# A change to a kernel

A Trainium2 kernel in raw Bass. Each change is traced through the code before it is run; then its result is given, and at the end why.

## The inputs

From the reference program:

~~~python
kernel_name = 'mk_adaln_d1_jaxref_r4_bd4b18'
~~~

The reference program's inputs, by name, type and shape:

~~~text
L0_attn_x: float32 [8, 1024, 256]
L0_attn_A: float32 [256, 256]
L0_attn_B: float32 [256, 256]
L0_attn_C: float32 [256, 256]
L0_attn_gamma: float32 [256]
L0_attn_beta: float32 [256]
L0_ffn_wf: float32 [256, 256]
L0_ffn_uf: float32 [256, 256]
L0_ffn_bf: float32 [256]
L0_ffn_wi: float32 [256, 256]
L0_ffn_ui: float32 [256, 256]
L0_ffn_bi: float32 [256]
L0_ffn_wc: float32 [256, 256]
L0_ffn_uc: float32 [256, 256]
L0_ffn_bc: float32 [256]
L0_ffn_wo: float32 [256, 256]
L0_ffn_uo: float32 [256, 256]
L0_ffn_bo: float32 [256]
L0_ffn_in_c: float32 [256]
L0_c: float32 [8, 256]
L0_wmod: float32 [256, 1536]
~~~

## The kernel

This version passes the check below. Parts that the changes do not touch are left out, as marked.

~~~python
import concourse.bass as bass
from concourse import mybir
from contextlib import ExitStack
class At:
    def __init__(self, i, c):
        self.i, self.c = i, c
    def lin(self, k, c0=0):
        c = k * self.c + c0
        return c if isinstance(self.i, int) else self.i * (2 * k) + c
    def half(self, k, back, c0=0):
        c = k * ((self.c - back) // 2) + c0
        return c if isinstance(self.i, int) else self.i * k + c
def adaln_kernel(nc, x, A, B, C, gamma, beta, wf, uf, bf, wi, ui, bi, wc, uc, bc, wo, uo, bo, in_c, cond, wmod, out):
# ... lines 14 to 19 left out
    P = 128
    NB, S, D = x.shape
    K = P // NB
    L = S // K
    H = D // P
    SKIP = 16
    PAIRS = L // 2
    SP0 = SKIP // 2
    RP1 = PAIRS - SP0
    W = 2 * D
    EPS = 1e-5
    TOL = 2.0 ** -18
    R1LAG = 5
    UNITS1 = PAIRS + 4
    EARLY = ["B", "A", "C"]
# ... lines 35 to 41 stand in the diff
    NT = L // TB
    HT = TB // 2
    POS = TB * K
    ML = 8
    XL = 10
    OL = XL + 9
    NU = NT * NB
    U0 = UNITS1 - RP1 - R1LAG
# ... lines 50 to 59 left out
    x_v = x.rearrange("b (k t) d -> (b k) (t d)", k=K)
    x_t = x.rearrange("b (k t) d -> b t k d", k=K)
    out_t = out.rearrange("b (k t) d -> b t k d", k=K)
# ... lines 63 to 67 left out
    with ctx:
        def sb(name, shape, dt=f32):
            return ctx.enter_context(nc.sbuf_tensor(name, shape, dt))
        def sem(name):
            return ctx.enter_context(nc.semaphore(name))
# ... lines 73 to 78 left out
        SPLIT = ["C", "wf", "wi", "wc", "uf", "ui", "uc", "wo"]
# ... lines 80 to 91 left out
        state = sb("state", [P, PAIRS * W])
        hsh = sb("hsh", [P, 2, H, NB, HT, K], f32r)
        hsl = sb("hsl", [P, 2, H, NB, HT, K], f32r)
        hs = sb("hs", [P, H, NB, 4, K])
# ... lines 96 to 111 left out
        pre = sb("pre", [P, D])
        h_skip = sb("h_skip", [P, D])
        h_end = sb("h_end", [P, D])
        stA = sb("stA", [P, 2, 2 * NB, 6])
        stB = sb("stB", [P, 2, 6])
        mvA = sb("mvA", [P, 2, 2])
# ... lines 118 to 122 left out
        ngA = sb("ngA", [P, 2])
# ... lines 124 to 133 left out
        mv, ve, rstd = mvA, veA, rstdA
        whi["B"], wlo["B"] = chi, clo
        ca1, sa = uvec[:, 0:D], uvec[:, D:W]
        hmT_hi, hmT_lo = (r[:, :, :, :].rearrange("p i m n -> p i (m n)") for r in (hi, lo))
        at = RAW * W
        raw = {n: state[:, at + i * W:at + (i + 1) * W].rearrange("p (m d) -> p m d", m=H) for i, n in enumerate(EARLY)}
        at += len(EARLY) * W
        for i, n in enumerate(LATE):
            raw[n] = wx[:, i, :].rearrange("p (m d) -> p m d", m=H)
        rows = wx[0:NB, len(LATE):len(LATE) + 2, :].rearrange("b i (j d) -> b (i j) d", j=2)
        shr = wx[0:NB, 0:2, :].rearrange("b i (j d) -> b (i j) d", j=2)[:, 0:3, :]
# ... lines 145 to 152 stand in the diff
        scT = state[:, at:at + H * NB].rearrange("p (k b) -> p k b", k=H)
# ... lines 154 to 159 stand in the diff
            "psR", "psC", "psT", "psF", "psI", "psG", "psW", "psO"))
        BANK = {"B": psI, "A": psG, "C": psI}
        LBANK = (psG, psI)
        q_ident = sem("q_ident")
        q_table = sem("q_table")
        q_w = {n: sem("q_w_" + n) for n in EARLY + LATE}
        q_wm = {n: sem("q_wm_" + n) for n in ("ca", "sa", "wm1", "wm2")}
        q_cond = sem("q_cond")
        q_bias = sem("q_bias")
# ... lines 169 to 181 left out
        q_colt = sem("q_colt")
# ... lines 183 to 202 left out
        a_park3 = [sem(f"a_park3_{i}") for i in range(3)]
        a_T = sem("a_T")
        a_hT = sem("a_hT")
        a_hl = sem("a_hl")
        a_sc = sem("a_sc")
        a_B = sem("a_B")
        a_xb = sem("a_xb")
        a_r = sem("a_r")
# ... lines 211 to 216 stand in the diff
        s_tG = [sem(f"s_tG{i}") for i in range(2)]
        s_h = [sem(f"s_hin{i}") for i in range(3)]
        s_r = sem("s_r")
        s_pre = sem("s_pre")
        s_tanh = sem("s_tanh")
        s_hsh = sem("s_hsh")
        s_hsl = sem("s_hsl")
        s_skip = sem("s_skip")
# ... lines 225 to 227 left out
        s_mvA = sem("s_mvA")
        s_veA = sem("s_veA")
        s_rA = sem("s_rA")
        s_ngA = sem("s_ngA")
        s_nA = sem("s_nA")
# ... lines 233 to 267 left out
        s_tL = sem("s_tL")
        s_oz = sem("s_oz")
        s_fin = sem("s_fin")
        s_out = sem("s_out")
        k_diff = sem("k_diff")
        k_sum = sem("k_sum")
        k_flag = sem("k_flag")
        s_apart = sem("s_apart")
# ... lines 276 to 282 stand in the diff
        of_end = [s_U, s_u, s_W, s_wx, s_ua, s_ot, s_ob, s_cl, s_Ul, s_uz, s_ub, s_oz, s_tL, s_fin, s_fp, *s_tG, k_flag, s_apart]
        r_over = sem("r_over")
# ... lines 285 to 291 stand in the diff
                if n < 2:
                    n = 0
                if n:
                    with eng.Fori(0, n) as i:
                        unit(At(i, a), a)
                        unit(At(i, a + 1), a + 1)
                for c in range(a + 2 * n, b):
                    unit(At(0, c), c)
        def pair1(v, ref, back):
            return v.lin(1, SP0 - back) if ref - back < RP1 else v.lin(1, -RP1 - back)
# ... lines 302 to 305 left out
        def row(p, off=0, n=W):
            return state[:, bass.ds(p * W + off, n)]
        def xb_of(t, m):
            return state[:, (t // 2) * W + m * D + (t % 2) * P:(t // 2) * W + m * D + (t % 2 + 1) * P]
        def pair_of(t, first):
            return t[:, :, :, first:first + 2, :].rearrange("p m b t k -> p m b (t k)")
        def by_chunk(t):
            return t.rearrange("p (b k) -> p b k", b=NB)
        def by_half(t):
            return t.rearrange("p (m b k) -> p m b k", m=H, b=NB)
        def tiles_of(n):
            b = n % NB
            return state[:, (n // NB) * HT * W:(n // NB + 1) * HT * W].rearrange("p (j b d) -> p j b d", j=2, b=NB)[:, :, b, :]
# ... lines 319 to 339 left out
        def rounds(eng, body, name):
            left = eng.alloc_register("rounds_" + name)
            eng.reg_mov(left, K)
            with eng.Fori(0, left) as r:
                body()
                eng.wait_ge(k_flag, 1)
                eng.reg_mov(left, eng.value_load(again[0:1, 0:1], min_val=0, max_val=K))
# ... lines 347 to 350 left out
        def _(sp):
            weights = dict(zip(("A", "B", "C", "wf", "wi", "wc", "uf", "ui", "uc", "wo", "uo"),
                               (A, B, C, wf, wi, wc, uf, ui, uc, wo, uo)))
            def load(what):
                if what == "cond":
                    sp.dma_start(cn, cond).then_inc(q_cond, 16)
                elif what == "ca":
                    sp.dma_start(wm[0][:, :, D:W], wmod_v[:, :, D:W]).then_inc(q_wm["ca"], 16)
                elif what == "sa":
                    sp.dma_start(wm[0][:, :, 0:D], wmod_v[:, :, 0:D]).then_inc(q_wm["sa"], 16)
                elif what in ("wm1", "wm2"):
                    j = int(what[2])
                    sp.dma_start(wm[j], wmod_v[:, :, j * W:(j + 1) * W]).then_inc(q_wm[what], 16)
                elif what[0] == "x":
                    i = int(what[1])
                    if i >= 6:
                        sp.wait_ge(a_tmp, 2 * (i - 5))
                    done = a_xp[i - 2] if 2 <= i < 6 else a_x[i % 2]
                    sp.dma_start(tile1(i), x_v[:, (SP0 + i) * W:(SP0 + i + 1) * W]).then_inc(done, 16)
                elif what == "bias":
                    for dst, src in ((bias[:, 0, :], bf), (bias[:, 1, :], bi), (bias[:, 2, :], bc), (c0[:, :], in_c)):
                        sp.dma_start(dst, src.rearrange("(m p) -> p m", p=P),
                                     allow_slow_non_contiguous=True).then_inc(q_bias, 16)
# ... lines 374 to 380 stand in the diff
            def unit1(v, ref):
                if has(ref, 8, PAIRS - 8):
                    sp.wait_ge(a_tmp, v.lin(2, -2))
                    p = pair1(v, ref, 0)
                    sp.dma_start(xin[:, ref % 2, :], x_v[:, bass.ds(p * W, W)]).then_inc(a_x[ref % 2], 16)
                if has(ref, 2, PAIRS):
                    sp.wait_ge(a_h, v.lin(2, -2))
                    p = pair1(v, ref, 2)
                    sp.dma_start(h_park[bass.ds(p * 2, 2), :, :].rearrange("t p d -> p t d"),
                                 two(htok(ref - 2))).then_inc(a_park3[(ref - 2) % 3] if ref - 2 < THREE else a_park[ref % 2], 16)
                for what in LOADS.get(ref, []):
# ... lines 392 to 432 left out
            def store(o):
                if o < LAST:
                    sp.wait_ge(s_fin, o + 1)
                elif o in ON_POOL:
# ... lines 437 to 442 left out
            def unit2(u):
# ... lines 444 to 451 left out
                for c, (_, _, _, at) in enumerate(CSEQ):
                    if c >= 5 and at == u + 2:
                        load_h(c)
                if has(u, ML + 1, NU - 2):
                    load_x(u - ML + 1)
                if u == XL:
                    sp.wait_ge(q_wobr, 1)
                    sp.dma_start(rows_d[:, 3, :], rows[:, 3, :]).then_inc(q_wobd, 16)
# ... lines 460 to 471 left out
            sp.reg_mov(left, K)
            with sp.Fori(0, left) as r:
                for what in FIRST:
                    load(what)
                walk(sp, RUNS1, unit1)
# ... lines 477 to 488 left out
                sp.reg_mov(left, sp.value_load(again[0:1, 0:1], min_val=0, max_val=K))
# ... lines 490 to 498 left out
        def _(pool):
            pool.memset(ident[:, :], 0.0).then_inc(q_ident, 1)
            pool.wait_ge(q_ident, 1)
            pool.affine_select(out=ident[:, :], in_=ident[:, :], compare_op=ALU.not_equal, fill=1.0, base=0,
                               pattern=[[-1, P]], channel_multiplier=1).then_inc(q_ident, 1)
            pool.memset(mhalf[:, :], -0.5).then_inc(q_ident, 1)
            pool.memset(ones[:, :], 1.0).then_inc(q_ident, 1)
            pool.memset(epst[:, :], EPS).then_inc(q_ident, 1)
            pool.memset(h_skip[:, :], 0.0).then_inc(q_ident, 1)
# ... lines 508 to 534 stand in the diff
                    pool.tensor_tensor(ve[:, :], mv[:, :, 1], epst[:, :], ALU.add).then_inc(a_ve, 1)
                    pool.wait_ge(a_ve, v.lin(1))
                    pool.tensor_tensor(rstd[:, :], ve[:, :], mhalf[:, :], ALU.pow).then_inc(a_rstd, 1)
                    if ref == 1:
                        pool.wait_ge(q_tab, 2)
                    for tt in range(2):
# ... lines 541 to 547 stand in the diff
            def low(p):
                pool.wait_ge(s_hsh, p + 1)
                j, t = p // 4 % 2, p % 4 * 2
                pool.tensor_tensor(pair_of(hsl[:, j], t), pair_of(hs, 2 * p % 4), pair_of(hsh[:, j], t).bitcast(f32),
                                   ALU.subtract).then_inc(s_hsl, 1)
            def xg_of(m):
                pool.wait_ge(s_x[m % 2], 32 * (m // 2 + 1))
                pool.wait_ge(s_tA[m % 2], 16 * (m // 2 + 1))
                xg = two(xin[:, m % 2, :])
                pool.tensor_tensor(xg, xg, both(tA[:, m % 2, D:W]), ALU.add).then_inc(s_xg, 1)
            def unit2(u):
                m, o = u - ML, u - OL
# ... lines 560 to 574 stand in the diff
                if has(o, 0, LAST):
                    pool.wait_ge(s_ot, o + 1)
# ... lines 577 to 582 stand in the diff
                if has(u, U0, PAIRS - U0) and u != ML:
                    if o >= 0:
                        pool.wait_ge(s_fin, o + 1)
                    elif norm:
                        pool.wait_ge(s_x1, m + 1)
                    low(u)
                if has(o + 1, 0, LAST):
                    if o >= 0:
# ... lines 591 to 594 left out
                    pool.tensor_tensor(t, t, uvec[:, :], ALU.add).then_inc(s_ua, 1)
                if norm:
                    pool.wait_ge(s_mvB, 2 * m + 2)
                    pool.tensor_tensor(veB[:, :], mvB[:, :, 1], epst[:, :], ALU.add).then_inc(s_veB, 1)
# ... lines 599 to 603 left out
                    pool.tensor_tensor(nmB[:, :], ngB[:, :], rstdB[:, :], ALU.mult).then_inc(s_nB, 1)
                if has(m, 1, NU - 2):
                    xg_of(m + 1)
            def last_outputs():
                pool.wait_ge(s_tL, 16 * 4)
                for i, o in enumerate(ON_POOL):
                    t = two(tanh_of(o))
                    pool.wait_ge(s_ot, LAST + TANHS.index(o) + 1)
                    pool.tensor_tensor(t, t, both(gb_of(o)), ALU.mult).then_inc(s_ob, 1)
                    pool.wait_ge(s_ob, LAST + i + 1)
                    pool.tensor_tensor(tiles_of(o), t, tiles_of(o), ALU.add).then_inc(s_fp, 1)
            def body():
                walk(pool, RUNS1, unit1)
# ... lines 617 to 621 left out
        def _(act):
# ... lines 623 to 625 left out
            def weight(name):
# ... lines 627 to 629 left out
                act.activation(dst[:, :, :], src, ACT.Copy).then_inc(q_whi, 1)
            def late(i):
                act.wait_ge(q_lT, i + 1)
                dst = whi[LATE[i]] if LATE[i] in whi else uoT
                act.activation(dst[:, :, :], LBANK[i % 2][:, :].rearrange("p (k d) -> p k d", k=H), ACT.Copy).then_inc(q_lhi, 1)
            def prepare():
                act.wait_ge(q_cond, 16)
                act.activation(csig, cn, ACT.Sigmoid).then_inc(q_sig, 1)
            def tanhs(v, tt):
# ... lines 639 to 644 stand in the diff
                if rec:
                    tanhs(v, 0)
                if ahead:
                    step(2 * p)
                if ref in LATE1:
                    late(LATE1[ref][0])
                if has(ref, 3, PAIRS):
                    act.wait_ge(a_T, v.lin(1, -2))
                    if ref >= 5:
                        act.wait_ge(a_B, v.lin(1, -4))
                    b = (ref - 3) % 2
# ... lines 656 to 661 stand in the diff
                if ref == 4:
                    act.wait_ge(q_mod, 4)
                    act.activation(mods[:, 2:4, :], psR[0:NB, :].rearrange("b (i d) -> b i d", i=2), ACT.Copy).then_inc(q_col, 1)
                if has(ref, 4, PAIRS):
                    act.wait_ge(a_B, v.lin(1, -3))
                    act.activation(row(pair1(v, ref, 4)), (psW, psO)[ref % 2][:, :], ACT.Copy).then_inc(a_xb, 1)
                if has(ref, 1, PAIRS):
                    act.wait_ge(a_rstd, v.lin(1))
                    for tt in range(2):
                        act.wait_ge(a_tmp, v.lin(2, tt - 1))
                        h = htok(ref - 1)[:, tt * D:(tt + 1) * D]
                        act.activation(h, h, ACT.Copy, scale=rstd[:, tt:tt + 1]).then_inc(a_sc, 1)
                if ref == 3:
                    act.wait_ge(q_mod, 3)
                    act.activation(mods[:, 0:2, :], psF[0:NB, :].rearrange("b (i d) -> b i d", i=2), ACT.Copy).then_inc(q_col, 1)
                if ref in (1, 3, 4):
                    weight({1: "B", 3: "A", 4: "C"}[ref])
# ... lines 679 to 684 stand in the diff
                    for m in range(H):
                        act.wait_ge(s_pre, 2 * t + m + 1)
                        act.activation(hs[:, m, :, t % 4, :], by_chunk(pre[:, m * P:(m + 1) * P]), ACT.Tanh).then_inc(s_tanh, 1)
                else:
                    act.wait_ge(s_pre, 2 * t + 2)
                    act.activation(hs[:, :, :, t % 4, :], by_half(pre[:, :]), ACT.Tanh).then_inc(s_tanh, H)
            def high(p):
                act.wait_ge(s_tanh, 4 * p + 4)
                if p >= 8:
                    act.wait_ge(s_C, projected(p // 8 - 1, p // 4 % 2))
                j, t = p // 4 % 2, p % 4 * 2
                act.activation(pair_of(hsh[:, j], t), pair_of(hs, 2 * p % 4), ACT.Copy).then_inc(s_hsh, 1)
            def normal(dst, m, nm, rstd, done):
                for j in range(2):
                    act.activation(dst[:, j * D:(j + 1) * D], tiles_of(m)[:, j, :], ACT.Identity, bias=nm[:, j:j + 1],
                                   scale=rstd[:, j:j + 1]).then_inc(done, 1)
            def xn_of(m):
# ... lines 702 to 707 stand in the diff
                act.activation(ngB[:, :], mvB[:, :, 0], ACT.Copy, scale=-1.0).then_inc(s_ngB, 1)
            def hi_of(n):
                act.wait_ge(s_T, n + 1)
                if n == 0:
                    act.wait_ge(q_cb, 2)
                if n >= 2:
                    act.wait_ge(s_W, n - 1)
                for k in range(H):
                    act.activation(hi[:, n % 2, k, :], psT[:, k * POS:(k + 1) * POS], ACT.Copy,
                                   scale=cb1T[:, k, n % NB:n % NB + 1]).then_inc(s_hi, 1)
            def unit2(u):
                rec = has(u, U0, PAIRS - U0)
# ... lines 720 to 730 stand in the diff
                    act.wait_ge(s_c, n)
                    act.activation(chi[:, :, :], cst[:, :, :], ACT.Copy).then_inc(s_chi, 1)
                if has(o, 0, LAST):
                    act.wait_ge(s_ua, o + 1)
                    act.activation(wx[:, o % NWX, :], wx[:, o % NWX, :], ACT.Tanh).then_inc(s_ot, 1)
                if u == ML + 1:
# ... lines 737 to 745 stand in the diff
                if rec and u != ML + 1:
                    step(2 * u + 1)
                if u == ML:
                    for i, src in enumerate((psW[0:NB, :], psI[0:NB, 0:D])):
                        act.wait_ge(q_gb, 3 + i)
                        act.activation(shr[:, 2 * i:2 * i + 2 - i, :], src.rearrange("b (i d) -> b i d", d=D), ACT.Copy).then_inc(q_shr, 1)
                if has(n + 1, 1, NU - 1):
                    hi_of(n + 1)
                if rec and u != ML:
                    high(u)
                if has(n, NB, LAST) and n % NB == 0:
# ... lines 757 to 759 left out
                    act.activation(uvec[:, :], psO[:, :], ACT.Copy).then_inc(s_u, 1)
                if has(n, 0, NU):
# ... lines 762 to 765 left out
                    for i, (dst, src, fn, s) in enumerate(((psF[:, :], psF, ACT.Sigmoid, s_f), (psI[:, :], psI, ACT.Sigmoid, s_i),
                                                           (gg[:, :, :].rearrange("p m n -> p (m n)"), psG, ACT.Tanh, s_g))):
# ... lines 768 to 773 left out
            def last_outputs():
                act.wait_ge(s_ua, LAST)
                for j, src in enumerate((psF, psG)):
                    act.wait_ge(s_Ul, j + 1)
                    act.activation(uvec[:, j * D:(j + 1) * D], src[:, 0:D], ACT.Copy).then_inc(s_u, 1)
                for i, o in enumerate(TANHS):
# ... lines 780 to 785 left out
                    act.activation(tanh_of(o), src, ACT.Tanh).then_inc(s_ot, 1)
            def body():
                prepare()
                walk(act, RUNS1, unit1)
# ... lines 790 to 794 left out
        def _(dve):
# ... lines 796 to 798 left out
            def prepare():
                dve.wait_ge(q_sig, 1)
                dve.tensor_tensor(csig, cn, csig, ALU.mult).then_inc(q_silu, 1)
                dve.wait_ge(q_scTp, 1)
                dve.tensor_copy(scE, psR[:, 0:H * NB].rearrange("p (k b o) -> p k b o", k=H, o=1)
                                .broadcast_to([P, H, NB, K])).then_inc(q_scT, 1)
# ... lines 805 to 809 left out
                dve.tensor_scalar(ca1, psC[:, D:W], 1.0, None, ALU.add).then_inc(q_tab, 1)
# ... lines 811 to 815 left out
            def split_tables():
                dve.wait_ge(q_bias, 16 * 7)
# ... lines 818 to 832 left out
            def adds1(v, tt):
                p = v.lin(1, SP0 - R1LAG)
                for m in range(H):
                    dve.wait_ge(a_r, v.lin(4, -4 * R1LAG + 2 * tt + m + 1))
                    dve.tensor_tensor(pre[:, m * P:(m + 1) * P], (psR, psF)[m][:, 0:P], row(p, m * 2 * P + tt * P, P),
                                      ALU.add).then_inc(a_pre, 1)
            def unit1(v, ref):
                rec, norm, ahead = has(ref, R1LAG, RP1), has(ref, 1, PAIRS), ref >= RP1 + R1LAG
                p = ref - RP1 - R1LAG
# ... lines 842 to 852 left out
                if rec:
                    dve.wait_ge(a_xb, v.lin(1, 1 - R1LAG))
                    adds1(v, 0)
                if ahead:
                    if p == 0:
                        boundary()
                    dve.wait_ge(a_xb, RP1 + p + 1)
                    step(2 * p)
                if ref - 1 in LATE1:
                    late(LATE1[ref - 1][1])
                if norm:
# ... lines 864 to 877 left out
                    elif pair >= THREE:
                        dve.wait_ge(a_park[(ref - 1) % 2], v.half(16, 1, -8 * THREE))
                    for tt in range(2):
                        dve.wait_ge(a_mv, v.lin(2, tt - 1))
                        dve.scalar_tensor_tensor(halfw(dst, tt), halfw(src, tt), mv[:, tt, 0:1], ca1,
                                                 ALU.subtract, ALU.mult).then_inc(a_tmp, 1)
# ... lines 884 to 886 left out
                if rec:
                    adds1(v, 1)
                if ahead:
                    step(2 * p + 1)
                if ref in LATE1:
                    late(LATE1[ref][0])
                if has(ref, 3, PAIRS):
                    dve.wait_ge(a_hT, v.lin(1, -2))
                    b = (ref - 3) % 2
                    dve.tensor_tensor(hmT_lo[:, b, :], (psT, psC)[b][:, :], hmT_hi[:, b, :].bitcast(f32),
                                      ALU.subtract).then_inc(a_hl, 1)
                count(0)
                count(1)
                if ref == 2:
                    weight_low(0, "B")
                if ref == 5:
                    weight_low(1, "C")
                if ref == 9:
                    dve.wait_ge(q_rowT, 1)
                    dve.tensor_scalar(cb1T[:, :, :], psG[:, 0:H * NB].rearrange("p (m b) -> p m b", m=H), 1.0, None, ALU.add).then_inc(q_cb, 1)
                    dve.tensor_copy(sbT[:, :, :], psG[:, H * NB:2 * H * NB].rearrange("p (m b) -> p m b", m=H)).then_inc(q_cb, 1)
# ... lines 908 to 916 stand in the diff
                    for m in range(H):
                        dve.wait_ge(s_r, 2 * t + m + 1)
                        dve.tensor_tensor(pre[:, m * P:(m + 1) * P], (psR, psF)[m][:, 0:P], xb[:, m, :], ALU.add).then_inc(s_pre, 1)
                else:
                    dve.wait_ge(s_r, 2 * t + 2)
                    dve.tensor_tensor(pre[:, :].rearrange("p (m n) -> p m n", m=H),
                                      psR[:, 0:D].rearrange("p (m n) -> p m n", m=H), xb, ALU.add).then_inc(s_pre, H)
            def projected_tiles(c):
# ... lines 925 to 927 left out
                z = state[:, T * HT * W + (j * NB + b) * D:T * HT * W + (j * NB + b + 2) * D]
                dve.tensor_tensor(z, (psC, psO)[c % 2][:, :], hin[:, c % 3, :], ALU.add).then_inc(s_z, 1)
# ... lines 930 to 933 left out
            def mean_var(m):
                dve.wait_ge(s_stA, 2 * max(projected(m // NB, j, m % NB // 2 * 2) for j in range(2)))
                dve.wait_ge(s_nA, m)
                apart(dve)
                for j in range(2):
                    dve.bn_aggr(mvA[:, j, :], stA[:, m // NB % 2, 2 * (m % NB) + j, :]).then_inc(s_mvA, 1)
# ... lines 940 to 948 left out
                    dve.bn_aggr(mvB[:, j, :], stB[:, j, :]).then_inc(s_mvB, 1)
            def scaled_rows(m):
                dve.wait_ge(s_zg, m + 1)
                dve.tensor_tensor(tiles_of(m), two(zn[:, :]), two(xin[:, m % 2, :]), ALU.add).then_inc(s_x1, 1)
            def unit2(u):
                rec = has(u, U0, PAIRS - U0)
                m, n, o = u - ML, u - XL, u - OL
                here = [c for c in range(len(CSEQ)) if CSEQ[c][3] == u]
# ... lines 957 to 963 stand in the diff
                if n == NU:
                    last_state()
                elif has(n - 1, 0, NU):
                    dve.wait_ge(s_i, 2 * n)
                    dve.wait_ge(s_g, 2 * n)
                    i2 = psI[:, :].rearrange("p (m n) -> p m n", m=H)
                    dve.tensor_tensor(i2, i2, gg[:, :, :], ALU.mult).then_inc(s_ig, 1)
# ... lines 971 to 976 left out
                    dve.tensor_tensor(cst[:, :, :], i2, gf[:, :, :], ALU.add).then_inc(s_c, 1)
                if has(m, 1, NU - 1) and m % NB:
                    mean_var(m)
                if u == ML:
                    projected_tiles(here[1])
                elif here:
# ... lines 983 to 987 left out
                    dve.tensor_tensor(clo[:, :, :], cst[:, :, :], chi[:, :, :].bitcast(f32), ALU.subtract).then_inc(s_clo, 1)
                if rec:
                    step(2 * u + 1)
                if u == SP0 - 1:
                    dve.wait_ge(s_tanh, 4 * SP0)
                    dve.tensor_copy(by_half(h_skip[:, :]), hs[:, :, :, (SKIP - 1) % 4, :]).then_inc(s_skip, 1)
                    projected_tiles(here[1])
# ... lines 995 to 1000 stand in the diff
                    dve.tensor_tensor(rows[:, 3, :], psG[0:NB, 0:D], bo_b, ALU.add).then_inc(q_wobr, 1)
                if has(n + 1, 0, NU):
                    dve.wait_ge(s_hi, 2 * n + 4)
                    for k in range(H):
                        dve.scalar_tensor_tensor(lo[:, (n + 1) % 2, k, :], psT[:, k * POS:(k + 1) * POS],
                                                 cb1T[:, k, (n + 1) % NB:(n + 1) % NB + 1],
                                                 hi[:, (n + 1) % 2, k, :].bitcast(f32), ALU.mult, ALU.subtract).then_inc(s_lo, 1)
                if u == XL - 1:
                    dve.wait_ge(q_shc, 1)
                    dve.tensor_tensor(biasT[:, :, :, :], psI[:, D:D + 3 * H * NB].rearrange("p (n m b) -> p n m b", n=3, m=H),
                                      bias[:, :, :].rearrange("p n (m o) -> p n m o", o=1).broadcast_to([P, 3, H, NB]),
                                      ALU.add).then_inc(q_bias0, 1)
                if has(m, 1, NU - 1):
                    scaled_rows(m)
                if has(o, 0, LAST):
                    dve.wait_ge(s_ob, o + 1)
                    dve.tensor_tensor(tiles_of(o), two(wx[:, o % NWX, :]), tiles_of(o), ALU.add).then_inc(s_fin, 1)
                if has(m, 1, NU - 1):
                    row_stats(m)
                if has(n, 0, NU):
# ... lines 1021 to 1024 left out
                    dve.tensor_tensor(gf[:, :, :], psF[:, :].rearrange("p (m n) -> p m n", m=H), prev, ALU.mult).then_inc(s_fc, 1)
                    dve.wait_ge(s_W, n + 1)
                    dve.wait_ge(s_tW[n % 2], 16 * (n // 2 + 1))
                    dve.tensor_tensor(two(sum_of(n)), two(sum_of(n) if n >= HELD else psW[:, :]), both(tW[:, n % 2, :]), ALU.add).then_inc(s_wx, 1)
                if u == PAIRS + 8:
                    dve.wait_ge(s_hsl, PAIRS)
                    dve.tensor_tensor(by_half(pre[:, :]), hs[:, :, :, (L - 1) % 4, :], by_half(h_end[:, :]), ALU.subtract).then_inc(k_diff, 1)
                    dve.wait_ge(k_diff, 1)
                    near = hs[:, 0, 0:4, :, :].rearrange("p b t k -> p (b t k)")
                    dve.tensor_scalar(near, pre[:, :], -TOL, None, ALU.is_ge).then_inc(k_diff, 1)
                    dve.wait_ge(k_diff, 2)
                    dve.scalar_tensor_tensor(pre[:, :], pre[:, :], TOL, near, ALU.is_le, ALU.mult).then_inc(k_diff, 1)
                    dve.wait_ge(k_diff, 3)
                    dve.reduce_sum(cnt[:, :], pre[:, :], AX.X).then_inc(k_diff, 1)
                if u == PAIRS + 9:
                    dve.wait_ge(k_sum, 1)
                    dve.tensor_scalar(miss[:, :], psT[0:1, 0:1], P * D - 0.5, float(K), ALU.is_lt, ALU.mult).then_inc(k_diff, 1)
                    dve.wait_ge(k_diff, 5)
                    dve.tensor_copy(again[:, :], miss[:, :]).then_inc(k_flag, 1)
            def last_state():
                for m in range(H):
# ... lines 1046 to 1048 left out
                    dve.tensor_tensor(i2, i2, gg[:, m, :], ALU.mult).then_inc(s_ig, 1)
# ... lines 1050 to 1052 left out
                    dve.tensor_tensor(cst[:, m, :], i2, gf[:, m, :], ALU.add).then_inc(s_cl, 1)
            def last_outputs():
                for j in range(2):
                    dve.wait_ge(s_u, NT + j)
                    half = slice(j * D, (j + 1) * D)
                    for o in TANHS[0:4]:
                        last = dve.tensor_tensor(tanh_of(o)[:, half], uvec[:, half], sum_of(o)[:, half], ALU.add)
                        if j:
                            last.then_inc(s_uz, 1)
                dve.wait_ge(s_tL, 16 * 4)
                for i, o in enumerate(o for o in range(LAST, NU) if o not in ON_POOL):
                    t = two(tanh_of(o))
                    dve.wait_ge(s_ot, LAST + TANHS.index(o) + 1)
                    dve.tensor_tensor(t, t, both(gb_of(o)), ALU.mult).then_inc(s_oz, 1)
                    dve.wait_ge(s_oz, i + 1)
                    dve.tensor_tensor(tiles_of(o), t, tiles_of(o), ALU.add).then_inc(s_fin, 1)
# ... lines 1069 to 1074 stand in the diff
                    unit2(u)
                last_outputs()
            rounds(dve, body, "dve")
        @block.tensor
        def _(pe):
            pe.wait_ge(q_ident, 7)
            def table(what, ps, first):
                pe.wait_ge(q_wm[what], 16)
# ... lines 1083 to 1092 left out
            def batch_columns():
                pe.wait_ge(q_col, 2)
                pe.wait_ge(q_whi, 2)
                for i in range(2):
                    for m in range(H):
                        at = (i * H + m) * NB
                        last = pe.transpose(psG[:, at:at + NB], mods[:, 2 - i, m * P:(m + 1) * P], ident[0:NB, 0:NB])
# ... lines 1100 to 1112 left out
            def late(i):
                if i == 0:
                    pe.wait_ge(q_cb, 2)
                elif i == 1:
# ... lines 1117 to 1131 left out
            def recur1(v, tt, first):
                for k in range(H):
                    if not first:
                        pe.wait_ge(a_tanh, v.lin(4, -4 * R1LAG + 2 * tt - 1 + k))
                    for m in range(H):
                        if k == 0 and m == 1 and not first:
                            pe.wait_ge(a_pre, v.lin(4, -4 * R1LAG + 2 * tt))
                        ins = pe.matmul((psR, psF)[m][:, 0:P], AT[:, k, m * P:(m + 1) * P], hs[:, k, :, 1 - tt, :],
                                        start=(k == 0), stop=(k == H - 1), skip_group_check=True)
                        if k == H - 1:
                            ins.then_inc(a_r, 1)
            def unit1(v, ref):
                rec, ahead = has(ref, R1LAG, RP1), ref >= RP1 + R1LAG
                p = ref - RP1 - R1LAG
                if ahead:
                    step(2 * p)
                if ref in LATE1:
                    late(LATE1[ref][0])
# ... lines 1150 to 1156 stand in the diff
                    if not has(ref, back, PAIRS):
                        return
                    if first == 0:
                        if ref == back:
                            pe.wait_ge(q_whi, 1)
                            pe.wait_ge(q_wlo, 1)
                        elif ref > back + 1:
                            pe.wait_ge(a_xb, v.lin(1, -1 - back))
                        pe.wait_ge(a_hT, v.lin(1, 1 - back))
                        pe.wait_ge(a_hl, v.lin(1, 1 - back))
# ... lines 1167 to 1173 left out
                    if end == 3 * H * H:
                        last.then_inc(a_B, 1)
                times_b(4, 0, 8)
                if rec:
                    recur1(v, 1, False)
                if ahead:
                    step(2 * p + 1)
                times_b(4, 8, 3 * H * H)
                if has(ref, 2, PAIRS):
                    if ref >= 4:
                        pe.wait_ge(a_hT, v.lin(1, -3))
                        pe.wait_ge(a_hl, v.lin(1, -3))
# ... lines 1186 to 1195 left out
                    batch_rows(2)
                if ref == 4:
                    weight("C")
                if ref == 8:
                    batch_columns()
                if ref in LATE1:
                    late(LATE1[ref][1])
            def step(t):
# ... lines 1204 to 1210 stand in the diff
                        if separate and k == 0 and m == 1 and t > 0:
                            pe.wait_ge(s_pre, 2 * t)
                        ps = (psR, psF)[m][:, 0:P] if separate else psR[:, m * P:(m + 1) * P]
                        ins = pe.matmul(ps, AT[:, k, m * P:(m + 1) * P], hs[:, k, :, (t - 1) % 4, :],
                                        start=(k == 0 and (separate or m == 0)),
                                        stop=(k == H - 1 and (separate or m == H - 1)), skip_group_check=True)
                        if k == H - 1 and separate:
                            ins.then_inc(s_r, 1)
                if not separate:
                    ins.then_inc(s_r, H)
# ... lines 1221 to 1241 left out
            def split3(ps, name, xhi, xlo, start, stop, at=0, columns=POS):
                n = 0
                for m in range(H):
                    for k in range(H):
                        for w, xx in ((whi, xhi), (whi, xlo), (wlo, xhi)):
                            n += 1
                            last = pe.matmul(ps[:, at + m * columns:at + (m + 1) * columns],
# ... lines 1249 to 1281 left out
            def times_wo(n):
# ... lines 1283 to 1290 left out
                for j in range(2):
                    c = 0
                    for k in range(H):
                        for h, w in ((hi, whi), (hi, wlo), (lo, whi)):
                            c += 1
                            last = pe.matmul(ps[:, j * D:(j + 1) * D], h[:, n % 2, k, j * P:(j + 1) * P], w["wo"][:, k, :],
# ... lines 1297 to 1306 left out
            def shift_wo():
# ... lines 1308 to 1310 left out
                pe.wait_ge(a_xb, PAIRS)
                n = 0
                for k in range(H):
                    for s, w in ((sbT_hi, whi), (sbT_hi, wlo), (sbT_lo, whi)):
                        n += 1
                        last = pe.matmul(psG[0:NB, 0:D], s[:, k, :], w["wo"][:, k, :], start=(n == 1), stop=(n == 3 * H))
# ... lines 1317 to 1326 left out
            def shift_columns():
                pe.wait_ge(q_shr, 2)
                for i in range(3):
                    for m in range(H):
                        at = D + (i * H + m) * NB
                        last = pe.transpose(psI[:, at:at + NB], shr[:, i, m * P:(m + 1) * P], ident[0:NB, 0:NB])
                last.then_inc(q_shc, 1)
            def unit2(u):
                n = u - XL
                x, rec = has(n, 0, NU), has(u, U0, PAIRS - U0)
                here = [c for c in range(len(CSEQ)) if CSEQ[c][3] == u]
                if u == ML:
                    project(here[0])
                if rec:
                    step(2 * u)
                if u == ML:
                    project(here[1])
                    shift_row(1)
                elif here:
# ... lines 1346 to 1349 left out
                if rec:
                    step(2 * u + 1)
                if u == ML - 1:
# ... lines 1353 to 1355 left out
                if u == ML:
# ... lines 1357 to 1389 left out
            def body():
                prepare()
                walk(pe, RUNS1, unit1)
# ... lines 1393 to 1415 left out
~~~

## The check

Each version is built for the chip and then run in the instruction-level simulator with its race detector on. The run must end, and the outputs must be finite and agree with the reference within bounds. A version can fail by a data race, a semaphore race, a deadlock, NaN or inf, wrong values, a read of memory that it has not written, or a refusal by the build. The simulator fills memory that was never written with NaN and refuses most reads of bytes that still belong to an earlier tile.

## Change 1, to the kernel above

~~~diff
--- before.py
+++ after.py
@@ -35,7 +35,8 @@
     LATE = ["wf", "wi", "wc", "uf", "ui", "uc", "wo", "uo"]
     FIRST = ["cond", "ca", "x0", "sa", "B", "x1", "x2", "wm1", "A", "x3", "wm2", "x4", "C", "x5"]
     LOADS = {3: ["bias"], 4: ["x6"], 5: ["x7", "wf"], 6: ["wi"], 7: ["wc"], 8: ["uf"], 9: ["ui"], 10: ["uc"],
-             11: ["wo"], 12: ["uo"], 13: ["tabs"]}
+             11: ["wo"], 12: ["uo"], 26: ["tabs"]}
+    PEELED = 18
     RAW = 12
     THREE = 8
     TB = 16
@@ -145,8 +146,6 @@
         bo_b = wx[0:NB, len(LATE) + 2, 0:D]
         wm = [state[:, at + 2 * j * W:at + 2 * (j + 1) * W].rearrange("p (k n) -> p k n", k=H) for j in range(3)]
         at += 6 * W
-        gamma_b = state[0:NB, at:at + D]
-        beta_b = state[0:NB, at + D:at + 2 * D]
         cn = state[0:NB, at + W:at + W + D]
         csig = state[0:NB, at + W + D:at + 2 * W]
         at += 2 * W
@@ -154,6 +153,9 @@
         scE = state[:, at + D:at + D + H * P].rearrange("p (k b n) -> p k b n", k=H, b=NB)
         at += W
         mods, signs, sizes = (state[0:NB, at + i * 4 * D:at + (i + 1) * 4 * D].rearrange("b (i d) -> b i d", i=4) for i in range(3))
+        at += 12 * D
+        gamma_b = state[0:NB, at:at + D]
+        beta_b = state[0:NB, at + D:at + 2 * D]
         def bank(name):
             return ctx.enter_context(nc.psum_tensor(name, [P, 512], f32))
         psR, psC, psT, psF, psI, psG, psW, psO = (bank(n) for n in (
@@ -211,6 +213,7 @@
         a_pre = sem("a_pre")
         a_tanh = sem("a_tanh")
         a_end = sem("a_end")
+        a_start = sem("a_start")
         s_x = [sem(f"s_xin{i}") for i in range(2)]
         s_tA = [sem(f"s_tA{i}") for i in range(2)]
         s_tW = [sem(f"s_tW{i}") for i in range(2)]
@@ -276,7 +279,7 @@
         of_start = [*q_w.values(), *q_wm.values(), q_cond, q_bias, q_wT, q_whi, q_wlo, q_lT, q_lhi, q_llo, q_sig,
                     q_silu, q_scTp, q_scT, q_mod, q_tab, q_col, q_colt, q_rowT, q_cb, q_rows, q_sbc, q_wob, q_wobr, q_wobd, q_gb, q_shr, q_shc, q_bias0,
                     *a_x, *a_xp, a_stats, a_mv, a_ve, a_rstd, a_tmp, a_h, *a_park, *a_park3, a_T, a_hT,
-                    a_hl, a_sc, a_B, a_xb, a_r, a_pre, a_tanh, a_end]
+                    a_hl, a_sc, a_B, a_xb, a_r, a_pre, a_tanh, a_end, a_start]
         of_middle = [*s_x, *s_tA, *s_tW, *s_h, s_r, s_pre, s_tanh, s_hsh, s_hsl, s_skip, s_C, s_z, s_stA, s_mvA, s_veA, s_rA, s_ngA, s_nA,
                      s_zn, s_xg, s_zg, s_x1, s_stB, s_mvB, s_veB, s_rB, s_ngB, s_nB, s_xn, s_T, s_hi, s_lo, *s_gate,
                      s_f, s_i, s_g, s_fc, s_ig, s_c, s_chi, s_clo, k_diff, k_sum]
@@ -285,7 +288,7 @@
         r_next = sem("r_next")
         def ranges(cuts, end):
             return list(zip(cuts, cuts[1:] + [end]))
-        RUNS1 = ranges([*range(max(LOADS) + 2), *range(RP1, UNITS1)], UNITS1)
+        RUNS1 = ranges([*range(PEELED), *range(RP1, UNITS1)], UNITS1)
         def walk(eng, runs, unit):
             for a, b in runs:
                 n = (b - a) // 2
@@ -374,7 +377,7 @@
                     for dst, src in ((gamma_b, gamma), (beta_b, beta), (bo_b, bo)):
                         sp.dma_start(dst, src.rearrange("(o n) -> o n", o=1).broadcast_to([NB, D])).then_inc(q_bias, 16)
                 elif what == "tabs":
-                    sp.wait_ge(q_colt, 8)
+                    sp.wait_ge(q_colt, 12)
                     sp.dma_start(rows_d[:, 0:3, :], rows[:, 0:3, :]).then_inc(q_rows, 16)
                 else:
                     sp.dma_start(raw[what], weights[what].rearrange("(m p) d -> p m d", p=P)).then_inc(q_w[what], 16)
@@ -508,27 +511,26 @@
             pool.memset(c0z[:, :, :], 0.0).then_inc(q_ident, 1)
             pool.wait_ge(q_ident, 7)
             def tables(i):
-                given = mods[:, 0:4:3, :]
+                g = i % 2
+                given, sign, size = mods[:, 3 * g, :], signs[:, g, :], sizes[:, g, :]
                 if i == 0:
                     pool.wait_ge(q_col, 2)
-                    pool.tensor_scalar(signs[:, 0:2, :], given, 0.0, 2.0, ALU.is_ge, ALU.mult).then_inc(q_colt, 1)
-                elif i == 1:
-                    pool.wait_ge(q_colt, 1)
-                    pool.tensor_scalar(signs[:, 0:2, :], signs[:, 0:2, :], -1.0, None, ALU.add).then_inc(q_colt, 1)
-                elif i == 2:
-                    pool.wait_ge(q_colt, 2)
-                    pool.tensor_tensor(sizes[:, 0:2, :], signs[:, 0:2, :], given, ALU.mult).then_inc(q_colt, 1)
-                elif i == 3:
-                    pool.wait_ge(q_colt, 3)
-                    pool.tensor_scalar(sizes[:, 0:2, :], sizes[:, 0:2, :], 0.25, None, ALU.max).then_inc(q_colt, 1)
-                elif i == 4:
-                    pool.wait_ge(q_colt, 4)
-                    pool.tensor_tensor(sizes[:, 0, :], sizes[:, 0, :], signs[:, 0, :], ALU.mult).then_inc(q_colt, 1)
-                    pool.tensor_tensor(rows[:, 2, :], sizes[:, 1, :], signs[:, 1, :], ALU.mult).then_inc(q_colt, 1)
+                elif i == 10:
+                    pool.wait_ge(q_bias, 16 * 7)
+                if i >= 2:
+                    pool.wait_ge(q_colt, i - 1)
+                if i < 2:
+                    pool.tensor_scalar(sign, given, 0.0, 2.0, ALU.is_ge, ALU.mult).then_inc(q_colt, 1)
+                elif i < 4:
+                    pool.tensor_scalar(sign, sign, -1.0, None, ALU.add).then_inc(q_colt, 1)
+                elif i < 6:
+                    pool.tensor_tensor(size, sign, given, ALU.mult).then_inc(q_colt, 1)
+                elif i < 8:
+                    pool.tensor_scalar(size, size, 0.25, None, ALU.max).then_inc(q_colt, 1)
+                elif i < 10:
+                    pool.tensor_tensor((size, rows[:, 2, :])[g], size, sign, ALU.mult).then_inc(q_colt, 1)
                 else:
-                    pool.wait_ge(q_bias, 16 * 7)
-                    pool.wait_ge(q_colt, 6)
-                    pool.tensor_tensor(rows[:, i - 5, :], sizes[:, 0, :], (gamma_b, beta_b)[i - 5], ALU.mult).then_inc(q_colt, 1)
+                    pool.tensor_tensor(rows[:, g, :], sizes[:, 0, :], (gamma_b, beta_b)[g], ALU.mult).then_inc(q_colt, 1)
             def unit1(v, ref):
                 if has(ref, 1, PAIRS):
                     pool.wait_ge(a_mv, v.lin(2))
@@ -541,7 +543,7 @@
                         pool.wait_ge(a_sc, v.lin(2, tt - 1))
                         h = htok(ref - 1)[:, tt * D:(tt + 1) * D]
                         pool.tensor_tensor(h, h, sa, ALU.add).then_inc(a_h, 1)
-                if 6 <= ref < 13:
+                if 6 <= ref < 18:
                     tables(ref - 6)
                 if ref >= RP1 + R1LAG:
                     low(ref - RP1 - R1LAG)
@@ -560,15 +562,14 @@
                 norm = has(m, 0, NU)
                 if u == ML:
                     xg_of(0)
-                if u == ML + 1:
-                    low(ML)
-                    xg_of(1)
                 if norm:
                     pool.wait_ge(s_mvA, 2 * m + 2)
                     pool.tensor_tensor(veA[:, :], mvA[:, :, 1], epst[:, :], ALU.add).then_inc(s_veA, 1)
                     pool.wait_ge(s_veA, m + 1)
                     pool.wait_ge(s_zn, 2 * m)
                     pool.tensor_tensor(rstdA[:, :], veA[:, :], mhalf[:, :], ALU.pow).then_inc(s_rA, 1)
+                    if u == ML + 1:
+                        low(ML)
                     pool.wait_ge(s_rA, m + 1)
                     pool.wait_ge(s_ngA, m + 1)
                     pool.tensor_tensor(nmA[:, :], ngA[:, :], rstdA[:, :], ALU.mult).then_inc(s_nA, 1)
@@ -577,6 +578,8 @@
                     pool.wait_ge(s_tG[o % 2], 16 * (o // 2 + 1))
                     t = two(wx[:, o % NWX, :])
                     pool.tensor_tensor(t, t, both(gb_of(o)), ALU.mult).then_inc(s_ob, 1)
+                if u == ML + 1:
+                    xg_of(1)
                 if norm:
                     pool.wait_ge(s_zn, 2 * m + 2)
                     pool.tensor_tensor(two(zn[:, :]), two(zn[:, :]), both(tA[:, m % 2, 0:D]), ALU.mult).then_inc(s_zg, 1)
@@ -639,6 +642,9 @@
                 for m in range(H):
                     act.wait_ge(a_pre, v.lin(4, -4 * R1LAG + 2 * tt + m + 1))
                     act.activation(hs[:, m, :, tt, :], by_chunk(pre[:, m * P:(m + 1) * P]), ACT.Tanh).then_inc(a_tanh, 1)
+            def starts():
+                for m in range(H):
+                    act.activation(hs[:, m, :, 3, 1:K], by_chunk(pre[:, m * P:(m + 1) * P])[:, :, 0:K - 1], ACT.Tanh).then_inc(a_start, 1)
             def unit1(v, ref):
                 rec, ahead = has(ref, R1LAG, RP1), ref >= RP1 + R1LAG
                 p = ref - RP1 - R1LAG
@@ -656,6 +662,8 @@
                     act.activation(hmT_hi[:, b, :], (psT, psC)[b][:, :], ACT.Copy).then_inc(a_hT, 1)
                 if rec:
                     tanhs(v, 1)
+                if ref == RP1 + R1LAG - 1:
+                    starts()
                 if ahead:
                     step(2 * p + 1)
                     high(p)
@@ -679,6 +687,8 @@
                 if ref in LATE1:
                     late(LATE1[ref][1])
             def step(t):
+                if t == 1:
+                    act.wait_ge(a_end, 3)
                 if t >= 4:
                     act.wait_ge(s_hsl, (t - 4) // 2 + 1)
                 if t < 2 * XL:
@@ -702,6 +712,10 @@
                 act.wait_ge(s_nB, m + 1)
                 act.wait_ge(s_T, m)
                 normal(xn2, m, nmB, rstdB, s_xn)
+            def ngA_of(m):
+                act.wait_ge(s_mvA, 2 * m + 2)
+                act.wait_ge(s_nA, m)
+                act.activation(ngA[:, :], mvA[:, :, 0], ACT.Copy, scale=-1.0).then_inc(s_ngA, 1)
             def ng_of(m):
                 act.wait_ge(s_mvB, 2 * m + 2)
                 act.wait_ge(s_nB, m)
@@ -720,11 +734,12 @@
                 m, n, o = u - ML, u - XL, u - OL
                 if u == ML + 1:
                     ng_of(0)
-                    xn_of(0)
                 if rec:
                     step(2 * u)
                 if u == ML + 1:
+                    xn_of(0)
                     high(ML)
+                    ngA_of(1)
                 if has(m - 1, 1, NU - 1):
                     xn_of(m - 1)
                 if has(n - 1, 0, NU) and (n - 1) % NB < NB - 1:
@@ -737,9 +752,8 @@
                     step(2 * u + 1)
                     hi_of(0)
                 if has(m, 0, NU):
-                    act.wait_ge(s_mvA, 2 * m + 2)
-                    act.wait_ge(s_nA, m)
-                    act.activation(ngA[:, :], mvA[:, :, 0], ACT.Copy, scale=-1.0).then_inc(s_ngA, 1)
+                    if m != 1:
+                        ngA_of(m)
                     act.wait_ge(s_nA, m + 1)
                     act.wait_ge(s_x1, m)
                     normal(zn, m, nmA, rstdA, s_zn)
@@ -908,9 +922,6 @@
             def boundary():
                 dve.wait_ge(a_tanh, 4 * RP1)
                 dve.tensor_copy(by_half(h_end[:, :]), hs[:, :, :, 1, :]).then_inc(a_end, 1)
-                dve.wait_ge(a_end, 2)
-                dve.tensor_copy(hs[:, :, :, 3, 1:K], by_half(h_end[:, :])[:, :, :, 0:K - 1]).then_inc(a_end, 1)
-                dve.memset(hs[:, :, :, 3, 0:1], 0.0).then_inc(a_end, 1)
             def step(t):
                 xb = state[:, (t // 2) * W:(t // 2 + 1) * W].rearrange("p (m t n) -> p m t n", m=H, t=2)[:, :, t % 2, :]
                 if t < 2 * XL:
@@ -957,7 +968,7 @@
                 if u == ML:
                     projected_tiles(here[0])
                     mean_var(0)
-                if rec:
+                if rec and u != ML + 1:
                     step(2 * u)
                 if u == ML - 1:
                     split_tables()
@@ -995,6 +1006,7 @@
                 if u == ML:
                     scaled_rows(0)
                     row_stats(0)
+                    step(2 * u + 2)
                     projected_tiles(here[2])
                 if u == ML + 1:
                     dve.wait_ge(q_gb, 1)
@@ -1069,6 +1081,7 @@
             def body():
                 prepare()
                 dve.tensor_copy(hs[:, :, :, 1, :], by_half(h_skip[:, :])).then_inc(a_end, 1)
+                dve.memset(hs[:, :, :, 3, 0:1], 0.0).then_inc(a_end, 1)
                 walk(dve, RUNS1, unit1)
                 dve.wait_ge(a_xb, PAIRS)
                 for u in range(U0, UNITS2):
@@ -1150,7 +1163,7 @@
                 if rec:
                     if ref == R1LAG:
                         pe.wait_ge(q_col, 2)
-                        pe.wait_ge(a_end, 1)
+                        pe.wait_ge(a_end, 2)
                         pe.wait_ge(q_whi, 2)
                     recur1(v, 0, ref == R1LAG)
                 def times_b(back, first, end):
@@ -1204,7 +1217,7 @@
                 separate = t < 2 * XL
                 for k in range(H):
                     if t == 0:
-                        pe.wait_ge(a_end, 4)
+                        pe.wait_ge(a_start, 1 + k)
                     else:
                         pe.wait_ge(s_tanh, 2 * t - 1 + k)
                     for m in range(H):
~~~

### Trace

1. Hunks in order.
- `LOADS` moves "tabs" from 13 to 26; `PEELED = 18` sets the cuts of `RUNS1`.
- `gamma_b`, `beta_b` move inside `state`, behind `mods/signs/sizes`.
- New semaphore `a_start`, added to `of_start`.
- SP waits `q_colt` 12 instead of 8.
- Pool `tables` becomes 12 single operations over refs 6..17.
- Pool unit 9 of phase 2: `low(ML)` goes behind the pow, `xg_of(1)` later.
- ACT `starts()` writes `hs` slot 3 from `pre`; `step(1)` waits `a_end` 3.
- ACT unit 9: `xn_of(0)` after `step(18)`, `ngA_of(1)` hoisted.
- DVE `boundary` loses a copy and a memset; the memset moves to `body`; `step(18)` moves into unit 8.
- PE waits `a_end` 2, then `a_start` 1+k.

2. Sizes. `near` views 4·4·K columns against `pre` of D. With H = 2, D = 256, so K = 16, NB = 8, W = 512. `state` in rows of W: RAW 12, early weights to 15, `wm` to 21, `cn/csig` rows 21..22, `scT/scE` row 23, mods 24-25, signs 26-27, sizes 28-29, gamma/beta row 30. PAIRS is not printed as a number. The layout suggests 32 (L = 64, RP1 = 24), and row 30 then fits.

3. Who overwrites these rows? ACT writes `row(pair1(v, ref, 4))`, which is row ref+4 below ref 28: row 24 at ref 20, 26 at 22, 28 at 24, 30 at 26. The old gamma row would be hit near ref 17; row 30 is free until 26. `bias` is loaded at ref 3 under the new names and `q_bias` 16*7 is waited at i = 10.

4. Run `tables`. i = 0, 1 write signs 0 and 1 from `mods[:, 0]`, `mods[:, 3]`, after `q_col` 2. i = 2 waits 1, i = 3 waits 2, i = 4 waits 3 (sign 0 done by i = 2), i = 6 waits 5, i = 8 waits 7, i = 9 waits 8 and writes `rows[:, 2, :]`, i = 10 waits 9 (size 0 from i = 8), i = 11 waits 10. Each wait covers the producer two places earlier, and the arithmetic equals the old one. Total 12.

5. Does the peeling keep ref 17 single? `RUNS1` gives (0,1)...(16,17), then (17,24). There n = 3, so `unit(At(i, 17), 17)` runs for c = 17, 19, 21 with ref 17. `6 <= ref < 18` holds, so `tables(11)` runs three times. `q_colt` ends at 14.

6. Does that repeat do harm? It rewrites `rows[:, 1, :]` with sizes 0 times beta, the same values, as long as the inputs stand. Row 28 is written by ACT at c = 24, row 30 at c = 26. The a_B wait at c = 24 reaches Pool's `a_h` in unit 22, issued after the last repeated operation. Also, ACT in unit 23 already waited `a_rstd` 23, an increment Pool makes two units after the last repeat. Pool's queue is FIFO per core, and each core handles its own partitions; NB = 8 partitions sit on core 0. Inputs are therefore intact.

7. Is the wait `q_colt` 12 then ambiguous? It stands at SP ref 26, behind `wait_ge(a_h, v.lin(2, -2))` = 50, which Pool reaches in unit 25 or later. Increments 13 and 14 are already past. The DMA reads `rows` after the last rewrite, and no printed wait needs exactly 12. Ref 26 is at or above RP1 = 24, hence peeled. First readers of `rows_d` are in left-out SP lines; nothing printed places them before ref 26.

8. Other refs under the loop start 17: `ref % 2` stays the parity of c, and `half(16, 1, -8 * THREE)` gives 8·16 - 8·THREE plus i·16 at c = 17, as it must.

9. `starts()` at ref RP1+R1LAG-1 = 28, peeled, last recurrence unit. `tanhs(v, 1)` has waited the last `a_pre` for both m. `pre` holds the last token, so slot 3 columns 1:K become the tanh of columns 0:K-1, equal to the shifted slot 1. Can DVE overwrite `pre` first? Its `step(0)` waits `s_r` 1, which follows the k = 1 matmul, which waits `a_start` 2. Closed. psF at k = 0, m = 1: `a_start` 1 follows the final `a_pre`, so the bank is read out.

10. Column 0 of slot 3: the memset in `body` is the second `a_end`; PE waited 2 at ref R1LAG. `boundary` makes `a_end` 3 and reads slot 1; ACT `step(1)` waits 3 before writing it. Slot 0 from `step(0)` is not read there. `h_end` lost its own DVE wait; its read at PAIRS+8 is after `s_hsl` PAIRS, which passes through ACT `step(1)`, hence `a_end` 3. The same-engine read-after-write hazard named in the Trainium skill's VectorE page is thereby covered.

11. Phase 2 cycles. DVE unit 8: `scaled_rows(0)`, `row_stats(0)`, `step(18)`, then the third projection. `step(18)` waits `s_r` 37, from PE unit 9, which needs `s_tanh` 36 from ACT `step(17)` in unit 8. Could PE unit 8 need the third `s_z`? That projection's bank was freed by the first; the PE tail is partly left out, and nothing printed asks for the third. `pre` is safe because k = 1 waits `s_tanh` 36. DVE skips `step(18)` in unit 9, so it runs once.

12. Unit 9. ACT: `ng_of(0)`, `step(18)` (s_hsl 8, from `low(7)`), `xn_of(0)` (s_nB 1, Pool unit 8), `high(8)` (s_tanh 36), `ngA_of(1)` (s_mvA 4 from DVE, s_nA 1). Pool: veA, pow, `low(8)` on s_hsh 9, then s_rA 2 and s_ngA 2, all supplied by ACT without needing Pool's later work. `xg_of(1)` precedes the zn multiply, so `s_zg` 2 still implies it for `scaled_rows(1)`. `m != 1` keeps `s_ngA` at one increment per m. No cycle.

13. Weighing. The riskiest access is the repeated `tables(11)` on rows 28 and 30. It is closed by `act.wait_ge(a_rstd, v.lin(1))` in unit 23. The new read of `pre` is closed by `pe.wait_ge(a_start, 1 + k)`. The residue is the left-out SP and PE lines. The forecast is a pass.

Verdict before the run: it passes the check (chance of passing: 77 in 100).

### Result

The version passed the check. It also gave the right result on a Trainium2 chip.

## Why change 1 passed

A near version failed with a semaphore race:

~~~text
SemaphoreRace: PE (I-7267) waits for semaphore $170 a_end >= 3, which can be met by Activation (I-2547) (incremented it to 3) and also by DVE (I-4731) (incremented it to 5): on hardware the wait may pass after either.
~~~

From that version to this one:

~~~diff
--- before.py
+++ after.py
@@ -214,4 +214,5 @@
         a_tanh = sem("a_tanh")
         a_end = sem("a_end")
+        a_start = sem("a_start")
         s_x = [sem(f"s_xin{i}") for i in range(2)]
         s_tA = [sem(f"s_tA{i}") for i in range(2)]
@@ -279,5 +280,5 @@
                     q_silu, q_scTp, q_scT, q_mod, q_tab, q_col, q_colt, q_rowT, q_cb, q_rows, q_sbc, q_wob, q_wobr, q_wobd, q_gb, q_shr, q_shc, q_bias0,
                     *a_x, *a_xp, a_stats, a_mv, a_ve, a_rstd, a_tmp, a_h, *a_park, *a_park3, a_T, a_hT,
-                    a_hl, a_sc, a_B, a_xb, a_r, a_pre, a_tanh, a_end]
+                    a_hl, a_sc, a_B, a_xb, a_r, a_pre, a_tanh, a_end, a_start]
         of_middle = [*s_x, *s_tA, *s_tW, *s_h, s_r, s_pre, s_tanh, s_hsh, s_hsl, s_skip, s_C, s_z, s_stA, s_mvA, s_veA, s_rA, s_ngA, s_nA,
                      s_zn, s_xg, s_zg, s_x1, s_stB, s_mvB, s_veB, s_rB, s_ngB, s_nB, s_xn, s_T, s_hi, s_lo, *s_gate,
@@ -644,5 +645,5 @@
             def starts():
                 for m in range(H):
-                    act.activation(hs[:, m, :, 3, 1:K], by_chunk(pre[:, m * P:(m + 1) * P])[:, :, 0:K - 1], ACT.Tanh).then_inc(a_end, 1)
+                    act.activation(hs[:, m, :, 3, 1:K], by_chunk(pre[:, m * P:(m + 1) * P])[:, :, 0:K - 1], ACT.Tanh).then_inc(a_start, 1)
             def unit1(v, ref):
                 rec, ahead = has(ref, R1LAG, RP1), ref >= RP1 + R1LAG
@@ -688,5 +689,5 @@
             def step(t):
                 if t == 1:
-                    act.wait_ge(a_end, 5)
+                    act.wait_ge(a_end, 3)
                 if t >= 4:
                     act.wait_ge(s_hsl, (t - 4) // 2 + 1)
@@ -1217,5 +1218,5 @@
                 for k in range(H):
                     if t == 0:
-                        pe.wait_ge(a_end, 3 + k)
+                        pe.wait_ge(a_start, 1 + k)
                     else:
                         pe.wait_ge(s_tanh, 2 * t - 1 + k)
~~~

The easiest place to break is the handover from first to second recurrence, where ACT's `starts()` fills `hs` slot 3 and PE's `step(0)` reads it. DVE's `boundary()` waits `a_tanh` 4*RP1, and `starts()` follows the same last tanhs on ACT, so neither is ordered before the other.

In the near version both incremented `a_end`. DVE's copy and memset make it 2, then two ACT increments and one DVE increment come in any order up to 5. PE's `a_end` 3 could be met by ACT I-2547, or by DVE's copy into `h_end` (I-4731, the only DVE increment after the first two, seen arriving last as 5). In the second order k = 0 could read slot 3 before its ACT write. The rule behind the message: a wait races when an increment that it did not count can also meet it and is ordered neither after the wait nor after the increments that it counted.

Here `starts()` alone increments `a_start`, and PE waits `pe.wait_ge(a_start, 1 + k)`. `a_end` is DVE only: 1 copy, 2 memset, 3 boundary. PE's `a_end` 2 at R1LAG covers column 0, and `act.wait_ge(a_end, 3)` keeps `step(1)` from overwriting slot 1 before `h_end` is copied. DVE cannot overwrite `pre` early: its `s_r` 1 follows the k = 1 matmul, behind `a_start` 2.

The trace in hindsight. The forecast was right. Steps 9 and 10 decided it: separate counts for slot 3 and for the `h_end` copy. The trace did not ask what sharing `a_end` would do.

Step 2 is false in "`cn/csig` rows 21..22": both start at `at + W` or later, so they fill row 22 only. Step 12 is false in "s_rA 2 and s_ngA 2, all supplied by ACT": `s_rA` 2 comes from Pool's own pow, issued before `low(ML)`. Neither changes the outcome.

PAIRS = 32 in step 2, and so the three trips of step 5, needed no guess: the printed lines give L = S // K = 64 and PAIRS = L // 2. Steps 7 and 11 leaned on left-out SP and PE lines. The pass shows no deadlock from the moved `step(18)` and no race over the moved rows.

To carry over. When a change moves a producer to another engine, list every increment of the semaphore its reader waits on; if a second engine's increment that the wait does not count can also meet it and is ordered neither after the wait nor after the increments that it counts, the count does not name the producer.
